# A change to a kernel

A Trainium2 kernel in raw Bass. Each change is traced through the code before it is run; then its result is given, and at the end why.

## The inputs

From the reference program:

~~~python
kernel_name = 'mk_recurrent_d1_jaxref_r8_1aa4d4'
_drawn_inputs = setup_inputs
def setup_inputs(seed: int=0):
    np.random.seed(seed)
    _w = jnp.asarray
    def _L0_attn_setup():
        import jax, jax.numpy as jnp
        import numpy as np
        DIM = 128
        DIM_HEADS = 128
        HEADS = 8
        DHEAD = DIM_HEADS // HEADS
        EPS = 1e-06
        def _l2norm(t, axis=-1):
            n = jnp.sqrt(jnp.sum(t * t, axis=axis, keepdims=True))
            return t / jnp.maximum(n, 1e-12)
        key = jax.random.key(seed)
        k1, k2, k3 = jax.random.split(key, 3)
        x = jax.random.normal(k1, (8, 512, DIM), dtype=jnp.float32)
        norm_weight = jnp.ones((DIM,), dtype=jnp.float32)
        w_qkv = jax.random.normal(k2, (3 * DIM_HEADS, DIM), dtype=jnp.float32) * (1.0 / np.sqrt(DIM))
        temperature = jnp.zeros((HEADS, 1, 1), dtype=jnp.float32)
        w_out = jax.random.normal(k3, (DIM, DIM_HEADS), dtype=jnp.float32) * (1.0 / np.sqrt(DIM_HEADS))
        return {'x': x, 'norm_weight': norm_weight, 'w_qkv': w_qkv, 'temperature': temperature, 'w_out': w_out}
    _L0_attn_in = _L0_attn_setup()
    def _L0_ffn_setup():
        import jax, jax.numpy as jnp
        import numpy as np
        B, S, D, E, F = (2, 256, 128, 8, 512)
        key = jax.random.key(seed)
        ks = jax.random.split(key, 4)
        return {'hidden_states': jax.random.normal(ks[0], (B, S, D), dtype=jnp.float32), 'Wr': jax.random.normal(ks[1], (D, E), dtype=jnp.float32) * (1.0 / np.sqrt(D)), 'W1': jax.random.normal(ks[2], (E, D, F), dtype=jnp.float32) * (1.0 / np.sqrt(D)), 'b1': jnp.zeros((E, F), dtype=jnp.float32), 'W2': jax.random.normal(ks[3], (E, F, D), dtype=jnp.float32) * (1.0 / np.sqrt(F)), 'b2': jnp.zeros((E, D), dtype=jnp.float32)}
    _L0_ffn_in = _L0_ffn_setup()
    _d = {'L0_attn_x': _L0_attn_in['x'], 'L0_attn_norm_weight': _L0_attn_in['norm_weight'], 'L0_attn_w_qkv': _L0_attn_in['w_qkv'], 'L0_attn_temperature': _L0_attn_in['temperature'], 'L0_attn_w_out': _L0_attn_in['w_out'], 'L0_ffn_Wr': _L0_ffn_in['Wr'], 'L0_ffn_W1': _L0_ffn_in['W1'], 'L0_ffn_b1': _L0_ffn_in['b1'], 'L0_ffn_W2': _L0_ffn_in['W2'], 'L0_ffn_b2': _L0_ffn_in['b2']}
    _x0 = _d['L0_attn_x']
    _d['L0_attn_x'] = jax.random.normal(jax.random.fold_in(jax.random.key(seed), 1), (2, 1024, 128), dtype=_x0.dtype)
    del _x0
    return _d
def setup_inputs(seed=0):
    import zlib
    import numpy as np
    out = dict(_drawn_inputs(seed))
    spreads = {'L0_attn_norm_weight': (1.0, 0.6),
     'L0_attn_temperature': (0.0, 2.0),
     'L0_ffn_b1': (0.0, 0.8),
     'L0_ffn_b2': (0.0, 0.8)}
    factors = {}
    for name, (base, spread) in spreads.items():
        noise = np.random.default_rng([zlib.crc32(name.encode()), seed]).standard_normal(out[name].shape)
        drawn = base * np.exp(spread * noise) if base else spread * noise
        out[name] = jnp.asarray(drawn.astype(out[name].dtype))
    for name, factor in factors.items():
        out[name] = (out[name] * factor).astype(out[name].dtype)
    return out
~~~

## The kernel

This version passes the check below. Parts that the changes do not touch are left out, as marked.

~~~python
import math
from contextlib import ExitStack, nullcontext
import concourse.bass as bass
from concourse import mybir
F32 = mybir.dt.float32
F32R = mybir.dt.float32r
BF16 = mybir.dt.bfloat16
F16 = mybir.dt.float16
I32 = mybir.dt.int32
ALU = mybir.AluOpType
ACT = mybir.ActivationFunctionType
AX_X = mybir.AxisListType.X
At = bass.IndirectOffsetOnAxis
P = 128
NB = 2
NJ = 16
JB = NJ // NB
T = P * NJ
E = 8
F = 512
FC = F // P
DH = 16
SHIFT = P.bit_length() - 1
NT = T // P + E - 1
SURE = T // P + 1
# ... lines 26 to 33 stand in the diff
WARM_RANK = 6
XC = 4
LG = 32
LAST_TURNS = SURE - 1
SHIFTED, RSTD, RA, RB, HALF_P = range(P, P + 5)
ROW = P + 8
# ... lines 40 to 42 left out
OUTSIDE = 1e30
# ... lines 44 to 52 stand in the diff
    x_v = x.rearrange("b (p j) d -> b p j d", p=P)
    out_v = out.rearrange("b n d -> (b n) d")
    rows = nc.dram_tensor("token_rows", (T, ROW), F32).ap()
    rows_v = rows.rearrange("(b p j) r -> b p j r", b=NB, p=P)
    rows_b = rows.rearrange("(b n) r -> b n r", b=NB)
    with ExitStack() as ctx:
        def sb(name, shape, dt=F32):
            return ctx.enter_context(nc.sbuf_tensor(name, shape, dt))
        def bank(name):
            return ctx.enter_context(nc.psum_tensor(name, [P, 512], F32))
        def sem(name):
            return ctx.enter_context(nc.semaphore(name))
# ... lines 65 to 67 left out
        before = sb("before", [P, P], BF16)
        head_gap = sb("head_gap", [P, P])
        head_rows = sb("head_rows", [E, P])
# ... lines 71 to 77 stand in the diff
        warm_row = sb("warm_row", [P, F], BF16)
        xe = sb("xe", [P, NJ, P])
        scal = sb("scal", [P, NJ, ROW - P])
# ... lines 81 to 83 left out
        nw = sb("nw", [P, P])
# ... lines 85 to 93 stand in the diff
        root = sb("root", [P, 2, NJ])
# ... lines 95 to 108 left out
        psum_e = sb("psum_e", [P, NJ])
        rfac = sb("rfac", [P, NJ])
        tiles_i = sb("tiles_i", [P, 2, E], I32)
        ee = sb("ee", [P, E, E])
        base = sb("base", [P, E])
# ... lines 114 to 123 left out
        late = sb("late", [P, NT])
        from_row = sb("from_row", [P, NT], I32)
# ... lines 126 to 134 stand in the diff
        gq = sb("gq", [P, NB, P])
        junk = sb("junk", [P, 2 * NB, P])
        n2 = sb("n2", [P, 2, NB])
        ni = sb("ni", [P, 2, NB])
        nt_ = sb("nt_", [P, 2, NB])
        simT = sb("simT", [P, NB, P])
        etemp = sb("etemp", [P, 1])
# ... lines 142 to 144 left out
        prob = sb("prob", [P, NB, P])
        psumA = sb("psumA", [P, NB])
        pinv = sb("pinv", [P, NB])
        att = sb("att", [P, NB, P])
        mid = sb("mid", [P, NB, P])
        mat_hi = sb("mat_hi", [P, NB * P], F32R)
        mat_lo = sb("mat_lo", [P, NB * P], F32R)
        xg = sb("xg", [P, NT, ROW])
        sg = sb("sg", [P, NT, P])
        xns = [sb(f"xns{i}", [P, P]) for i in range(2)]
# ... lines 155 to 163 stand in the diff
        banks = [bank(f"bank{i}") for i in range(8)]
        hT_ps, xT_ps, y_ps, s_ps = banks[4:6], banks[6:8], (banks[0], banks[3]), banks[1:3]
# ... lines 166 to 169 left out
        wmean_ps, temp_ps = banks[6][:, 0:E], banks[6][:, E:E + 1]
        slots_ps = banks[6][:, 0:NT]
        wT_ps = banks[7]
        gram_ps = banks[3][:, 0:NB * P].rearrange("p (b c) -> p b c", b=NB)
        gq_ps = banks[0][:, 0:NB * P].rearrange("p (b c) -> p b c", b=NB)
        nat_ps = [banks[1 + i][:, 0:NB * P].rearrange("p (b c) -> p b c", b=NB) for i in range(2)]
        simT_ps = banks[3][:, 0:NB * P].rearrange("p (b c) -> p b c", b=NB)
        sim_ps = banks[1][:, 0:NB * P].rearrange("p (b c) -> p b c", b=NB)
        b1_ps = banks[4][:, 0:FC * NT].rearrange("p (c t) -> p c t", c=FC)
        mid_ps = banks[3][:, 0:NB * P].rearrange("p (b c) -> p b c", b=NB)
        mat_ps = banks[2][:, 0:NB * P]
# ... lines 181 to 189 stand in the diff
        late_result_out = [sem(f"late_result_out{k}") for k in range(SURE, NT)]
        pool_step, dve_step = sem("pool_step"), sem("dve_step")
        warm_ready, ident_ready, const_ready = sem("warm_ready"), sem("ident_ready"), sem("const_ready")
        warm_row_ready, ln2_ready = sem("warm_row_ready"), sem("ln2_ready")
# ... lines 194 to 202 left out
        in_tile_ready, in_slot_ready, slots_done = sem("in_tile_ready"), sem("in_slot_ready"), sem("slots_done")
        norms_ready, half_ready = sem("norms_ready"), sem("half_ready")
        from_ready, to_ready, tables_ready = sem("from_ready"), sem("to_ready"), sem("tables_ready")
        b1t_done, b1t_ready = sem("b1t_done"), sem("b1t_ready")
        wn_ready, wT_done, wT_ready, temp_done = sem("wn_ready"), sem("wT_done"), sem("wT_ready"), sem("temp_done")
        gram_done, gram_ready, gq_done, gq_ready = sem("gram_done"), sem("gram_ready"), sem("gq_done"), sem("gq_ready")
        nat_done, n2_ready = sem("nat_done"), sem("n2_ready")
        nln_ready, nroot_ready, etemp_ready = sem("nln_ready"), sem("nroot_ready"), sem("etemp_ready")
        simT_done, simT_ready, sim_done = sem("simT_done"), sem("simT_ready"), sem("sim_done")
        sim_ready, prob_ready, att_ready = sem("sim_ready"), sem("prob_ready"), sem("att_ready")
# ... lines 213 to 243 stand in the diff
            sp.dma_start(wout[:], w_out).then_inc(att_w_in, 16)
# ... lines 245 to 283 stand in the diff
            steps = [0]
            def link(ins):
                steps[0] += 1
                ins.then_inc(pool_step, 1)
                pool.wait_ge(pool_step, steps[0])
            g = nc.gpsimd
            link(g.memset(ones[:], 1.0))
# ... lines 291 to 296 stand in the diff
                            pattern=[[1, P]], channel_multiplier=-1)
# ... lines 298 to 304 stand in the diff
            g.affine_select(out=earlier_e[:], in_=earlier_e[:], compare_op=ALU.is_gt, fill=0.0, base=0,
                            pattern=[[1, E], [-1, E]], channel_multiplier=0)
# ... lines 307 to 317 left out
            g.tensor_tensor(wn[:], wqkv[:], nw[:].unsqueeze(1).to_broadcast([P, 3, P]), ALU.mult).then_inc(wn_ready, 1)
# ... lines 319 to 326 left out
            last.then_inc(norms_ready, 1)
            for j in XR_POOL:
# ... lines 329 to 335 stand in the diff
                    used = count_used(mybir.EngineType.Pool)
# ... lines 337 to 350 stand in the diff
            steps = [0]
            def link(ins):
                steps[0] += 1
                ins.then_inc(dve_step, 1)
                dve.wait_ge(dve_step, steps[0])
            def mark(ins):
                steps[0] += 1
                ins.then_inc(dve_step, 1)
                return steps[0]
# ... lines 360 to 366 stand in the diff
            def means(g4):
# ... lines 368 to 370 left out
            for g4 in range(XC):
                dve.wait_ge(x_in[g4], 16)
# ... lines 373 to 406 left out
            v.scalar_tensor_tensor(out=shift[:], in0=mv[:, :, 0].unsqueeze(1).to_broadcast([P, 2, NJ]), scalar=-1.0,
                                   in1=rs[:], op0=ALU.mult, op1=ALU.mult).then_inc(shift_ready, 1)
# ... lines 409 to 418 left out
            base_at = mark(v.tensor_scalar(tiles_i[:, 0, :], total_ps, float(P - 1), None, ALU.add))
            dve.wait_ge(expo_ready, 1)
# ... lines 421 to 430 stand in the diff
            after(rank_at)
            with nc.allow_low_precision(reason="sums of whole numbers below 2**24, and int32 holds them"):
# ... lines 433 to 461 left out
            slots_of(2)
# ... lines 463 to 485 stand in the diff
                    last = v.scalar_tensor_tensor(out=junk[:, i * NB + b, :], in0=nat_ps[i][:, b, :], scalar=1.0, in1=wn[:, i, :],
# ... lines 487 to 492 stand in the diff
            link(v.tensor_tensor(nt_[:], nt_[:], n2[:], ALU.mult))
            link(v.scalar_tensor_tensor(out=ni[:], in0=nt_[:], scalar=1.5, in1=ni[:], op0=ALU.add, op1=ALU.mult))
            dve.wait_ge(simT_done, 1)
            for b in range(NB):
                last = v.tensor_scalar(simT[:, b, :], simT_ps[:, b, :], ni[:, 1, b:b + 1], None, ALU.mult)
# ... lines 498 to 528 stand in the diff
                v.tensor_tensor(lo[:], kept[:], hi[:], ALU.subtract).then_inc(xT_split, 1)
            def attention(k):
                dve.wait_ge(s0_ready, k + 1)
                row = xg[:, bass.ds(k, 1), :].rearrange("p a r -> p (a r)")
# ... lines 533 to 546 stand in the diff
                dve.wait_ge(q_done, k + 1)
# ... lines 548 to 550 left out
                v.scalar_tensor_tensor(out=us[:], in0=qs[k % RING][:], scalar=half_p, in1=acc, op0=ALU.mult,
                                       op1=ALU.mult).then_inc(u_done, 1)
            def add_x(k):
                row = xg[:, bass.ds(k, 1), :].rearrange("p a r -> p (a r)")
                dve.wait_ge(u_done, k + 1)
                v.tensor_tensor(row[:, 0:P], us[:], row[:, 0:P], ALU.add).then_inc(o_ready, 1)
            def turn(i, odd):
                def on(k):
# ... lines 559 to 565 stand in the diff
                    for k in attention_of(i - 1):
                        attention(k)
                    if on(i - 2):
                        gate(i - 2, odd)
                    for k in attention_of(i - 1):
                        times_attention(k)
                        add_x(k)
# ... lines 573 to 596 stand in the diff
                a.activation(lgT[:, first * P:stop * P], lgT_ps[first][:, first * P:stop * P], ACT.Copy
                             ).then_inc(lgT_ready, stop - first)
            for g4 in range(XC):
                act.wait_ge(xT_tok_done, g4 + 1)
                a.activation(xT[:, g4 * F:(g4 + 1) * F], banks[g4][:], ACT.Copy).then_inc(xT_tok_ready, 1)
            keep_logits(0, XC - 1)
            keep_logits(XC - 1, XC)
            act.wait_ge(var_ready, 1)
# ... lines 605 to 634 stand in the diff
                a.activation(xns[odd][:], xg[:, k, 0:P], ACT.Identity, bias=xg[:, k, SHIFTED:SHIFTED + 1],
                             scale=xg[:, k, RSTD:RSTD + 1]).then_inc(xn_ready, 1)
# ... lines 637 to 641 left out
            def gelu(k, odd, chunks):
                act.wait_ge(hT_done, k + 1)
# ... lines 644 to 646 left out
                                        bias=b1t[:, c, k:k + 1])
# ... lines 648 to 656 stand in the diff
                if i + 3 < NT:
# ... lines 658 to 665 left out
            def turn(i, odd):
                def on(k):
                    return 0 <= k < NT
                for k in attention_of(i - 1):
                    with if_used(act, used, k):
                        attention(k)
                if on(i + 3) and i + 3 not in NORM_DVE:
                    with if_used(act, used, i + 3):
                        normalise(i + 3, 1 - odd)
                if on(i):
                    with if_used(act, used, i):
                        gelu(i, odd, range(FC // 2))
                if on(i - 2):
                    with if_used(act, used, i - 2):
                        tanh(i - 2, odd)
# ... lines 681 to 703 stand in the diff
                if i < LAST_TURNS:
# ... lines 705 to 708 left out
        def _(pe):
            t = nc.tensor
            def keep_warm(count, bank):
                for _ in range(count):
                    t.matmul(bank[:], ones_bf[:], warm_row[:], start=True, stop=True)
# ... lines 714 to 722 left out
            def transposes(g4):
                pe.wait_ge(x_in[g4], 16)
                for j in range(g4 * 4, g4 * 4 + 4):
                    last = t.transpose(banks[g4][:, (j % 4) * P:(j % 4 + 1) * P], xe[:, j, :], ident[:])
                last.then_inc(xT_tok_done, 1)
# ... lines 728 to 734 left out
            def logits(g4):
                pe.wait_ge(lgT_ready, g4 + 1)
                last = t.transpose(banks[4][:, g4 * P:(g4 + 1) * P], lgT[:, g4 * P:(g4 + 1) * P], ident[:])
                if g4 == XC - 1:
# ... lines 739 to 748 stand in the diff
            logits_T(3)
# ... lines 750 to 754 left out
            t.transpose(wT_ps[:, 2 * P:3 * P], wout[:], ident[:]).then_inc(wT_done, 1)
            pe.wait_ge(const_ready, 1)
            t.matmul(temp_ps, head_rows[:], temp[:], start=True, stop=True).then_inc(temp_done, 1)
# ... lines 758 to 779 left out
            for c in range(1, NG):
                last = t.matmul(rank4[:, c:, :, :], ones_bf[:],
                                group[:, 0:NG - c, :].unsqueeze(2).to_broadcast([P, NG - c, GJ, E]),
# ... lines 783 to 788 stand in the diff
                if j % GJ == 0:
                    pe.wait_ge(in_slot_ready, j // GJ + 1)
# ... lines 791 to 816 stand in the diff
                    last = t.transpose(sim_ps[:, b, :], simT[:, b, :], ident[:])
                last.then_inc(sim_done, 1)
            def middle():
                pe.wait_ge(att_ready, 1)
                for b in range(NB):
                    last = t.matmul(mid_ps[:, b, :], att[:, b, :], wout_T, start=True, stop=True)
                last.then_inc(mid_done, 1)
            def matrices():
                pe.wait_ge(mid_ready, 1)
                for b in range(NB):
# ... lines 827 to 836 stand in the diff
                else:
                    pe.wait_ge(xn_ready, k + 1 - sum(n < k for n in NORM_DVE))
                wait_kept(k - 2)
# ... lines 840 to 849 stand in the diff
                need(pe, s_ready, k - 1)
                pe.wait_ge(xT_split, k + 1)
                hi, lo = xT_hi[k % RING], xT_lo[k % RING]
                t.matmul(s_ps[k % 2][:, 0:NB * P], hi[:], mat_hi[:], start=True, stop=False)
# ... lines 854 to 864 stand in the diff
                    return 0 <= k < NT
                if on(i + 2):
                    with if_used(pe, used, i + 2):
                        transpose_x(i + 2, odd)
                if on(i + 1):
                    with if_used(pe, used, i + 1):
                        product1(i + 1, 1 - odd)
                with if_used(pe, used, i - 1):
                    for k in attention_of(i):
# ... lines 874 to 892 stand in the diff
# ... lines 893 to 911 left out
~~~

## The check

Each version is built for the chip and then run in the instruction-level simulator with its race detector on. The run must end, and the outputs must be finite and agree with the reference within bounds. A version can fail by a data race, a semaphore race, a deadlock, NaN or inf, wrong values, a read of memory that it has not written, or a refusal by the build. The simulator fills memory that was never written with NaN and refuses most reads of bytes that still belong to an earlier tile.

## Change 1, to the kernel above

~~~diff
--- before.py
+++ after.py
@@ -26,8 +26,7 @@
 RING = 4
 XT_RING = 6
 FLIGHT = 4
-EARLY = 2
-NORM_DVE = (2, 3, 4)
+NORM_DVE = (1, 2, 3, 4)
 MAT_TURN = 2
 WARM_UP = 18
 WARM_X = 6
@@ -44,9 +43,13 @@
 NOWHERE = 4 * T
 GJ = 4
 NG = NJ // GJ
-XR_POOL = (3, 5, 7, 9, 11, 13)
-W2_FIRST = 3
+XR_POOL = (3, 5, 7, 9, 11, 13, 15)
+SCAL_AFTER = 4
+FIRST_LOAD = 4
+PART = 32
+PARTS = 2 * PART + E
 WARM_LOOP = 3
+WARM_GRAM = 2
 def attention_of(turn):
     return [k for k in range(NT) if max(k + 1, MAT_TURN + k // 2) == turn]
 def build(nc, x, norm_w, w_qkv, temperature, w_out, w_r, w1, b1, w2, b2, out):
@@ -71,7 +74,9 @@
         slot_iota = sb("slot_iota", [P, P, GJ], F16)
         tile_iota = sb("tile_iota", [P, NT, NJ], F16)
         tile_start = sb("tile_start", [P, NT])
-        own_e = sb("own_e", [E, 1])
+        own_i = sb("own_i", [P, 1], I32)
+        own_m = sb("own_m", [P, 1], I32)
+        own_e = sb("own_e", [P, 1])
         rev_e = sb("rev_e", [P, E])
         earlier_e = sb("earlier_e", [P, E, E])
         id1 = sb("id1", [P, NJ], F16)
@@ -85,9 +90,13 @@
         wn = sb("wn", [P, 3, P])
         temp = sb("temp", [E, 1])
         wr = sb("wr", [P, E])
+        w1s = sb("w1s", [P, E * F])
         w2s = sb("w2s", [P, E * F])
         b1s = sb("b1s", [E, F])
-        b2r = [sb(f"b2r{i}", [P, P]) for i in range(RING)]
+        b2f = sb("b2f", [P, P])
+        b2d = sb("b2d", [P, P])
+        b2m = sb("b2m", [P, P], BF16)
+        b2p = sb("b2p", [P, P], BF16)
         stats = sb("stats", [P, NJ, 6])
         mv = sb("mv", [P, NJ, 2])
         v12 = sb("v12", [P, 2, NJ])
@@ -126,9 +135,9 @@
         to_row = sb("to_row", [P, NT], I32)
         et = sb("et", [P, NT, E - 1])
         ef = sb("ef", [P, NT])
-        of_e = sb("of_e", [E, NT])
-        e128_at = sb("e128_at", [1, NT + 1], I32)
-        e512_at = sb("e512_at", [1, NT + 1], I32)
+        of_e = sb("of_e", [PARTS, NT])
+        of_b = sb("of_b", [PARTS, NT], BF16)
+        e512_at = sb("e512_at", [1, 1 + NT], I32)
         b1t = sb("b1t", [P, FC, NT])
         wT = sb("wT", [P, 3 * P])
         gram = sb("gram", [P, NB, P])
@@ -155,9 +164,7 @@
         xTs = [sb(f"xTs{i}", [P, P]) for i in range(XT_RING)]
         xT_hi = [sb(f"xT_hi{i}", [P, P], F32R) for i in range(RING)]
         xT_lo = [sb(f"xT_lo{i}", [P, P], F32R) for i in range(RING)]
-        w1r = [sb(f"w1r{i}", [P, F]) for i in range(RING)]
         gs = [sb(f"gs{i}", [P, F]) for i in range(2)]
-        zs = [sb(f"zs{i}", [P, P]) for i in range(2)]
         th = [sb(f"th{i}", [P, P]) for i in range(2)]
         qs = [sb(f"qs{i}", [P, P]) for i in range(RING)]
         us = sb("us", [P, P])
@@ -181,9 +188,8 @@
         x_in = [sem(f"x_in{i}") for i in range(NJ // 4)]
         att_w_in = sem("att_w_in")
         wr_in = sem("wr_in")
-        w1_in = [sem(f"w1_in{i}") for i in range(RING)]
-        w2_in, b1_in = sem("w2_in"), sem("b1_in")
-        b2_in = [sem(f"b2_in{i}") for i in range(RING)]
+        w1_in, w2_in, b1_in, b2_in = sem("w1_in"), sem("w2_in"), sem("b1_in"), sem("b2_in")
+        b2_zero, own_ready, b2_ready = sem("b2_zero"), sem("own_ready"), sem("b2_ready")
         rows_out = sem("rows_out")
         row_in = [sem(f"row_in{i}") for i in range(FLIGHT)]
         result_out = sem("result_out")
@@ -213,31 +219,28 @@
         mid_done, mid_ready, mat_done = sem("mid_done"), sem("mid_ready"), sem("mat_done")
         xn_ready, xT_done, xT_ready = sem("xn_ready"), sem("xT_done"), sem("xT_ready")
         xT_split, mat_split = sem("xT_split"), sem("mat_split")
-        xT_early = sem("xT_early")
         xn_dve = sem("xn_dve")
         hT_done, gelu_ready = sem("hT_done"), sem("gelu_ready")
         s_done, s0_ready, s_ready = sem("s_done"), sem("s0_ready"), sem("s_ready")
-        y_done, z_ready, tanh_ready = sem("y_done"), sem("z_ready"), sem("tanh_ready")
+        y_done, tanh_ready = sem("y_done"), sem("tanh_ready")
         q_done, u_done, o_ready = sem("q_done"), sem("u_done"), sem("o_ready")
         def need(eng, semaphore, value):
             if value > 0:
                 eng.wait_ge(semaphore, value)
-        b2_v = b2.rearrange("e d -> (e d)")
-        w1_v = w1.rearrange("e d f -> (e d) f")
-        def offsets(engine, table, most, first=0, stop=NT + 1):
+        def offsets(first, stop):
             return nc.values_load_multi_w_load_instructions(
-                table[0:1, first:stop], engines=[engine], min_val=0, max_val=most,
+                e512_at[0:1, first:stop], engines=[mybir.EngineType.PE], min_val=0, max_val=(E - 1) * F,
                 skip_runtime_bounds_check_because="an expert is 0 to 7 by its construction")[1]
         def count_used(engine):
             return nc.values_load_multi_w_load_instructions(
-                e128_at[0:1, NT:NT + 1], engines=[engine], min_val=0, max_val=NT,
+                e512_at[0:1, 0:1], engines=[engine], min_val=0, max_val=NT,
                 skip_runtime_bounds_check_because="it is 16 to 23 by its construction")[1][0]
         def if_used(eng, used, k):
             return nullcontext() if k < SURE else eng.If(used > k)
-        block = ctx.enter_context(nc.Block())
+        block = ctx.enter_context(nc.Block(no_gpsimd_drain=True))
         @block.sync
         def _(sp):
-            for i in range(0, XC, 2):
+            for i in (0, 2, 3):
                 j = i * 4 % JB
                 sp.dma_start(xe[:, i * 4:(i + 1) * 4, :], x_v[i * 4 // JB, :, j:j + 4, :]).then_inc(x_in[i], 16)
             sp.dma_start(wqkv[:], w_qkv.rearrange("(s o) c -> o s c", s=3)).then_inc(att_w_in, 16)
@@ -245,39 +248,22 @@
             sp.dma_start(nw[:], norm_w.partition_broadcast(P)).then_inc(att_w_in, 16)
             sp.dma_start(temp[:], temperature.rearrange("h a b -> h (a b)")).then_inc(att_w_in, 16)
             sp.dma_start(b1s[:], b1).then_inc(b1_in, 16)
-            sp.dma_start(rows_b[0, :, 0:P], x[0]).then_inc(rows_out, 16)
-            def load_w2(e):
-                sp.dma_start(w2s[:, e * F:(e + 1) * F].rearrange("f (c d) -> f c d", c=FC),
-                             w2[e].rearrange("(c f) d -> f c d", c=FC)).then_inc(w2_in, 16)
-            for e in range(W2_FIRST):
-                load_w2(e)
-            sp.wait_ge(norms_ready, 1)
-            sp.wait_ge(half_ready, 1)
+            sp.wait_ge(b2_zero, 1)
+            for i in range(3):
+                sp.dma_start(b2f[i * PART:i * PART + E, :], b2).then_inc(b2_in, 16)
             for b in range(NB):
-                sp.dma_start(rows_v[b, :, :, P:ROW], scal[:, b * JB:(b + 1) * JB, :]).then_inc(rows_out, 16)
-            for e in range(W2_FIRST, E):
-                load_w2(e)
+                sp.dma_start(rows_b[b, :, 0:P], x[b]).then_inc(rows_out, 16)
+            sp.dma_start(w1s[:].rearrange("d (e f) -> d e f", e=E), w1.rearrange("e d f -> d e f")).then_inc(w1_in, 16)
+            sp.dma_start(w2s[:].rearrange("f (e c d) -> f e c d", e=E, c=FC),
+                         w2.rearrange("e (c f) d -> f e c d", c=FC)).then_inc(w2_in, 16)
             sp.wait_ge(tables_ready, 1)
-            row_off = offsets(mybir.EngineType.SP, e128_at, (E - 1) * P, 0, RING)
-            def load_w1(k):
-                sp.dma_start(w1r[k % RING][:], w1_v[bass.ds(row_off[k], P), :]).then_inc(w1_in[k % RING], 16)
-            def load_b2(k):
-                sp.dma_start(b2r[k % RING][:], b2_v[bass.ds(row_off[k], P)].partition_broadcast(P)
-                             ).then_inc(b2_in[k % RING], 16)
-            for k in range(RING):
-                load_w1(k)
-            for k in range(RING):
-                load_b2(k)
-            row_off += offsets(mybir.EngineType.SP, e128_at, (E - 1) * P, RING, NT + 1)
-            for k in range(RING, NT):
-                with if_used(sp, row_off[NT], k):
-                    sp.wait_ge(hT_done, k - RING + 1)
-                    load_w1(k)
-                    sp.wait_ge(z_ready, k - RING + 1)
-                    load_b2(k)
-            for k in reversed(range(SURE, NT)):
-                with if_used(sp, row_off[NT], k):
-                    sp.wait_ge(late_result_out[k - SURE], 16)
+            used = count_used(mybir.EngineType.SP)
+            def wait_late(k):
+                if k < NT:
+                    with if_used(sp, used, k):
+                        wait_late(k + 1)
+                        sp.wait_ge(late_result_out[k - SURE], 16)
+            wait_late(SURE)
             sp.wait_ge(result_out, 16 * SURE)
         @block.gpsimd
         def _(pool):
@@ -291,6 +277,7 @@
             g.affine_select(out=ident[:], in_=ones[:], compare_op=ALU.is_equal, fill=0.0, base=0,
                             pattern=[[-1, P]], channel_multiplier=1).then_inc(ident_ready, 1)
             g.memset(wrc[:, E:LG], 0.0).then_inc(wrc_zero, 1)
+            g.iota(own_i[:], [[0, 1]], base=0, channel_multiplier=1).then_inc(own_ready, 1)
             g.memset(scal[:], 0.0)
             g.memset(ln2[:], math.log(2.0)).then_inc(ln2_ready, 1)
             g.affine_select(out=before[:], in_=ones[:], compare_op=ALU.is_gt, fill=0.0, base=0,
@@ -298,7 +285,6 @@
             g.iota(slot_iota[:], [[1, P], [0, GJ]], base=0, channel_multiplier=0, allow_small_or_imprecise_dtypes=True)
             g.iota(tile_iota[:], [[1, NT], [0, NJ]], base=0, channel_multiplier=0, allow_small_or_imprecise_dtypes=True)
             g.iota(tile_start[:], [[1, NT]], base=0, channel_multiplier=0, allow_small_or_imprecise_dtypes=True)
-            g.iota(own_e[:], [[0, 1]], base=0, channel_multiplier=1, allow_small_or_imprecise_dtypes=True)
             g.iota(rev_e[:], [[-1, E]], base=E, channel_multiplier=0, allow_small_or_imprecise_dtypes=True)
             g.iota(id1[:], [[T // NB, NB], [1, JB]], base=1, channel_multiplier=JB, allow_small_or_imprecise_dtypes=True)
             link(g.memset(earlier_e[:], 1.0))
@@ -329,7 +315,6 @@
                 g.tensor_scalar(xr[:, j, :], xe[:, j, :], rs[:, 1, j:j + 1], shift[:, 1, j:j + 1],
                                 ALU.mult, ALU.add).then_inc(xr_pool, 1)
             pool.wait_ge(rows_out, 16 * 2 * NB)
-            pool.wait_ge(from_ready, 1)
             for k in range(NT):
                 if k == FLIGHT:
                     pool.wait_ge(tables_ready, 1)
@@ -337,14 +322,17 @@
                 with nullcontext() if k < SURE else if_used(pool, used, k):
                     if k >= FLIGHT:
                         pool.wait_ge(row_in[k % FLIGHT], 16 * (k // FLIGHT))
-                    g.indirect_dma_start(xg[:, k, :], None, rows, At(ap=from_row[:, k:k + 1], axis=0)
-                                         ).then_inc(row_in[k % FLIGHT], 16)
+                    gather = g.indirect_dma_start(xg[:, k, :], None, rows, At(ap=from_row[:, k:k + 1], axis=0))
+                    if k == 0:
+                        gather.wait_op(from_ready, 1, "sem-ge")
+                    gather.then_inc(row_in[k % FLIGHT], 16)
             pool.wait_ge(to_ready, 1)
             for k in range(NT):
                 with if_used(pool, used, k):
-                    g.indirect_dma_start(out_v, At(ap=to_row[:, k:k + 1], axis=0), xg[:, k, 0:P], None,
-                                         bounds_check=T - 1, oob_is_err=False
-                                         ).wait_op(o_ready, k + 1, "sem-ge").then_inc(result_out if k < SURE else late_result_out[k - SURE], 16)
+                    scatter = g.indirect_dma_start(out_v, At(ap=to_row[:, k:k + 1], axis=0), xg[:, k, 0:P], None,
+                                                   bounds_check=T - 1, oob_is_err=False)
+                    scatter.wait_op(o_ready, k + 1, "sem-ge")
+                    scatter.then_inc(result_out if k < SURE else late_result_out[k - SURE], 16)
         @block.vector
         def _(dve):
             v = nc.vector
@@ -360,7 +348,11 @@
             def after(count):
                 dve.wait_ge(dve_step, count)
             v.memset(ones_bf[:], 1.0).then_inc(warm_ready, 1)
+            v.memset(b2f[:], 0.0).then_inc(b2_zero, 1)
             v.memset(warm_row[:], 0.0).then_inc(warm_row_ready, 1)
+            dve.wait_ge(own_ready, 1)
+            link(v.tensor_scalar(own_m[:], own_i[:], PART - 1, None, ALU.bitwise_and))
+            v.tensor_copy(own_e[:], own_m[:])
             dve.wait_ge(wmean_done, 1)
             v.scalar_tensor_tensor(out=wrc[:, 0:E], in0=wmean_ps, scalar=-1.0 / P, in1=wr[:],
                                    op0=ALU.mult, op1=ALU.add).then_inc(wrc_ready, 1)
@@ -421,10 +413,10 @@
             p_at = mark(v.tensor_reduce(psum_e[:], expo[:], AX_X, ALU.add))
             after(base_at)
             base_at = mark(v.tensor_scalar(tiles_i[:, 1, :], tiles_i[:, 0, :], SHIFT, None, ALU.arith_shift_right))
+            after(p_at)
+            v.reciprocal(scal[:, :, HALF_P - P], psum_e[:]).then_inc(half_ready, 1)
             dve.wait_ge(rank_done, 1)
             rank_at = mark(v.tensor_tensor(rank[:], rank_ps, chosen[:], ALU.mult))
-            after(p_at)
-            v.reciprocal(scal[:, :, HALF_P - P], psum_e[:]).then_inc(half_ready, 1)
             after(base_at)
             base_at = mark(v.tensor_tensor(ee[:], earlier_e[:], tiles_i[:, 1, :].unsqueeze(1).to_broadcast([P, E, E]),
                                            ALU.mult))
@@ -463,23 +455,6 @@
             slots_of(3)
             et_at = mark(v.tensor_tensor(et[:], base[:, 1:E].unsqueeze(1).to_broadcast([P, NT, E - 1]),
                                          tile_start[:].unsqueeze(2).to_broadcast([P, NT, E - 1]), ALU.is_le))
-            dve.wait_ge(slots_done, 1)
-            v.tensor_scalar(from_row[:], slots_ps, -1.0, 0.0, ALU.add, ALU.max).then_inc(from_ready, 1)
-            after(et_at)
-            et_at = mark(v.tensor_reduce(ef[:], et[:], AX_X, ALU.add))
-            late_at = mark(v.tensor_scalar(late[:], slots_ps, 0.0, float(NOWHERE), ALU.is_equal, ALU.mult))
-            after(et_at)
-            v.tensor_scalar(e128_at[:, 0:NT], ef[0:1, :], float(P), None, ALU.mult)
-            v.tensor_scalar(e512_at[:, 0:NT], ef[0:1, :], float(F), None, ALU.mult)
-            with nc.allow_low_precision(reason="a sum of small whole numbers, and int32 holds it"):
-                v.tensor_reduce(e128_at[:, NT:], tiles_i[0:1, 1, :], AX_X, ALU.add)
-                v.tensor_reduce(e512_at[:, NT:], tiles_i[0:1, 1, :], AX_X, ALU.add)
-            v.tensor_scalar(of_e[:], ef[0:E, :], own_e[:, 0:1], None, ALU.is_equal).then_inc(tables_ready, 1)
-            after(late_at)
-            v.scalar_tensor_tensor(out=to_row[:], in0=slots_ps, scalar=-1.0, in1=late[:], op0=ALU.add, op1=ALU.add
-                                   ).then_inc(to_ready, 1)
-            dve.wait_ge(tables_ready, 1)
-            used = count_used(mybir.EngineType.DVE)
             for i in range(2):
                 dve.wait_ge(nat_done, i + 1)
                 for b in range(NB):
@@ -487,6 +462,19 @@
                                                   op0=ALU.mult, op1=ALU.mult, accum_out=n2[:, i, b:b + 1])
             link(last)
             v.tensor_scalar(n2[:], n2[:], NORM_FLOOR * NORM_FLOOR, None, ALU.max).then_inc(n2_ready, 1)
+            dve.wait_ge(slots_done, 1)
+            v.tensor_scalar(from_row[:], slots_ps, -1.0, 0.0, ALU.add, ALU.max).then_inc(from_ready, 1)
+            after(et_at)
+            et_at = mark(v.tensor_reduce(ef[:], et[:], AX_X, ALU.add))
+            late_at = mark(v.tensor_scalar(late[:], slots_ps, 0.0, float(NOWHERE), ALU.is_equal, ALU.mult))
+            with nc.allow_low_precision(reason="a sum of small whole numbers, and int32 holds it"):
+                v.tensor_reduce(e512_at[:, 0:1], tiles_i[0:1, 1, :], AX_X, ALU.add)
+            after(et_at)
+            v.tensor_scalar(e512_at[:, 1:], ef[0:1, :], float(F), None, ALU.mult)
+            v.tensor_scalar(of_e[:], ef[0:PARTS, :], own_e[0:PARTS, 0:1], None, ALU.is_equal).then_inc(tables_ready, 1)
+            after(late_at)
+            v.scalar_tensor_tensor(out=to_row[:], in0=slots_ps, scalar=-1.0, in1=late[:], op0=ALU.add, op1=ALU.add
+                                   ).then_inc(to_ready, 1)
             dve.wait_ge(n2_ready, 1)
             dve.wait_ge(nroot_ready, 1)
             link(v.scalar_tensor_tensor(out=nt_[:], in0=ni[:], scalar=-0.5, in1=ni[:], op0=ALU.mult, op1=ALU.mult))
@@ -498,31 +486,42 @@
             last.then_inc(simT_ready, 1)
             dve.wait_ge(etemp_ready, 1)
             link(v.tensor_scalar(qscale[:], ni[:, 0, :], etemp[:, 0:1], -1.0, ALU.mult, ALU.mult))
+            dve.wait_ge(tables_ready, 1)
+            used = count_used(mybir.EngineType.DVE)
             dve.wait_ge(sim_done, 1)
             for b in range(NB):
                 last = v.scalar_tensor_tensor(out=sim[:, b, :], in0=sim_ps[:, b, :], scalar=qscale[:, b:b + 1],
                                               in1=head_gap[:], op0=ALU.mult, op1=ALU.add)
             link(last)
             v.tensor_reduce(smin[:], sim[:], AX_X, ALU.min).then_inc(sim_ready, 1)
-            dve.wait_ge(prob_ready, 1)
-            link(v.reciprocal(pinv[:], psumA[:]))
-            for b in range(NB):
-                last = v.tensor_scalar(att[:, b, :], prob[:, b, :], pinv[:, b:b + 1], None, ALU.mult)
-            last.then_inc(att_ready, 1)
+            def weights():
+                dve.wait_ge(prob_ready, 1)
+                link(v.reciprocal(pinv[:], psumA[:]))
+                for b in range(NB):
+                    last = v.tensor_scalar(att[:, b, :], prob[:, b, :], pinv[:, b:b + 1], None, ALU.mult)
+                last.then_inc(att_ready, 1)
+            def biases():
+                dve.wait_ge(b2_in, 48)
+                link(v.tensor_copy(b2p[0:PARTS, :], b2f[0:PARTS, :]))
+                link(v.tensor_tensor(b2d[0:PARTS, :], b2f[0:PARTS, :], b2p[0:PARTS, :], ALU.subtract))
+                v.tensor_copy(b2p[PART:2 * PART, :], b2d[PART:2 * PART, :])
+                with nc.allow_low_precision(reason="the middle 8 of 24 bits; what is left goes into the last part"):
+                    link(v.tensor_copy(b2m[2 * PART:PARTS, :], b2d[2 * PART:PARTS, :]))
+                with nc.allow_low_precision(reason="the last 8 of 24 bits, and bf16 holds them"):
+                    v.tensor_tensor(b2p[2 * PART:PARTS, :], b2d[2 * PART:PARTS, :], b2m[2 * PART:PARTS, :], ALU.subtract)
+                v.tensor_copy(of_b[:], of_e[:]).then_inc(b2_ready, 1)
             def keep_xT(k):
                 dve.wait_ge(xT_done, k + 1)
                 need(dve, hT_done, k - XT_RING + 1)
+                need(dve, xT_split, k - XT_RING + 1)
                 v.tensor_copy(xTs[k % XT_RING][:], xT_ps[k % 2][:, 0:P]).then_inc(xT_ready, 1)
             def normalise(k):
                 dve.wait_ge(row_in[k % FLIGHT], 16 * (k // FLIGHT + 1))
-                dve.wait_ge(xT_done, k - 1)
+                need(dve, xT_done, k - 1)
                 v.tensor_scalar(xns[k % 2][:], xg[:, k, 0:P], xg[:, k, RSTD:RSTD + 1], xg[:, k, SHIFTED:SHIFTED + 1],
                                 ALU.mult, ALU.add).then_inc(xn_dve, 1)
             def split_xT(k):
-                if k < EARLY:
-                    dve.wait_ge(xT_early, k + 1)
-                else:
-                    dve.wait_ge(xT_ready, k + 1 - EARLY)
+                dve.wait_ge(xT_ready, k + 1)
                 need(dve, s_done, k - RING + 1)
                 kept, hi, lo = xTs[k % XT_RING], xT_hi[k % RING], xT_lo[k % RING]
                 link(v.tensor_copy(hi[:], kept[:]))
@@ -533,14 +532,10 @@
                 acc = sg[:, bass.ds(k, 1), :].rearrange("p a r -> p (a r)")
                 v.scalar_tensor_tensor(out=acc, in0=s_ps[k % 2][:, P:2 * P], scalar=row[:, RB:RB + 1], in1=acc,
                                        op0=ALU.mult, op1=ALU.add).then_inc(s_ready, 1)
-            def ffn_out(k, odd):
-                dve.wait_ge(y_done, k + 1)
-                dve.wait_ge(b2_in[k % RING], 16 * (k // RING + 1))
-                v.tensor_tensor(zs[odd][:], y_ps[odd][:, 0:P], b2r[k % RING][:], ALU.add).then_inc(z_ready, 1)
             def gate(k, odd):
                 dve.wait_ge(tanh_ready, k + 1)
                 need(dve, u_done, k - RING + 1)
-                v.scalar_tensor_tensor(out=qs[k % RING][:], in0=th[odd][:], scalar=1.0, in1=zs[odd][:],
+                v.scalar_tensor_tensor(out=qs[k % RING][:], in0=th[odd][:], scalar=1.0, in1=y_ps[odd][:, 0:P],
                                        op0=ALU.add, op1=ALU.mult).then_inc(q_done, 1)
             def times_attention(k):
                 acc = sg[:, bass.ds(k, 1), :].rearrange("p a r -> p (a r)")
@@ -559,7 +554,7 @@
                     return 0 <= k < NT
                 if i + 3 in NORM_DVE:
                     normalise(i + 3)
-                if EARLY <= i + 2 < NT:
+                if on(i + 2):
                     with if_used(dve, used, i + 2):
                         keep_xT(i + 2)
                 with if_used(dve, used, i - 2):
@@ -573,24 +568,26 @@
                 for k in attention_of(i + 2):
                     with if_used(dve, used, k):
                         split_xT(k)
-                if on(i - 1):
-                    with if_used(dve, used, i - 1):
-                        ffn_out(i - 1, 1 - odd)
+            keep_xT(0)
+            normalise(1)
+            weights()
+            keep_xT(1)
+            dve.wait_ge(mid_done, 1)
+            v.tensor_copy(mid[:], mid_ps).then_inc(mid_ready, 1)
+            biases()
             normalise(2)
             turn(0, 0)
+            turn(1, 1)
             dve.wait_ge(mat_done, 1)
             link(v.tensor_copy(mat_hi[:], mat_ps))
             v.tensor_tensor(mat_lo[:], mat_ps, mat_hi[:], ALU.subtract).then_inc(mat_split, 1)
-            for i in range(1, NT + 2):
+            for i in range(2, NT + 2):
                 turn(i, i % 2)
         @block.scalar
         def _(act):
             a = nc.scalar
             act.dma_start(wr[:], w_r).then_inc(wr_in, 16)
-            for i in range(1, XC, 2):
-                j = i * 4 % JB
-                act.dma_start(xe[:, i * 4:(i + 1) * 4, :], x_v[i * 4 // JB, :, j:j + 4, :]).then_inc(x_in[i], 16)
-            act.dma_start(rows_b[1, :, 0:P], x[1]).then_inc(rows_out, 16)
+            act.dma_start(xe[:, 4:8, :], x_v[0, :, 4:8, :]).then_inc(x_in[1], 16)
             a.preload_act_table_set("natural_log_exp_and_others")
             def keep_logits(first, stop):
                 act.wait_ge(lgT_done, stop)
@@ -605,30 +602,35 @@
             a.activation(root[:], v12[:], ACT.Ln).then_inc(ln_ready, 1)
             act.wait_ge(ln_ready, 1)
             a.activation(root[:], root[:], ACT.Exp, scale=-0.5).then_inc(root_ready, 1)
+            act.wait_ge(wT_done, 1)
+            a.activation(wT[:], wT_ps[:, 0:3 * P], ACT.Copy).then_inc(wT_ready, 1)
+            act.wait_ge(temp_done, 1)
+            a.activation(etemp[:], temp_ps, ACT.Exp).then_inc(etemp_ready, 1)
             act.wait_ge(rs_ready, 1)
             act.wait_ge(shift_ready, 1)
             for j in range(NJ):
                 if j not in XR_POOL:
                     a.activation(xr[:, j, :], xe[:, j, :], ACT.Identity, bias=shift[:, 1, j:j + 1],
                                  scale=rs[:, 1, j:j + 1]).then_inc(xr_act, 1)
-                if j == 1:
+                if j == 0:
                     act.wait_ge(below_ready, 1)
                     act.wait_ge(ln2_ready, 1)
                     a.activation(expo[:], below[:], ACT.Exp, bias=ln2[:, 0:1]).then_inc(expo_ready, 1)
-            act.wait_ge(wT_done, 1)
-            a.activation(wT[:], wT_ps[:, 0:3 * P], ACT.Copy).then_inc(wT_ready, 1)
-            act.wait_ge(temp_done, 1)
-            a.activation(etemp[:], temp_ps, ACT.Exp).then_inc(etemp_ready, 1)
+                if j == SCAL_AFTER:
+                    act.wait_ge(norms_ready, 1)
+                    act.wait_ge(half_ready, 1)
+                    for b in range(NB):
+                        act.dma_start(rows_v[b, :, :, P:ROW], scal[:, b * JB:(b + 1) * JB, :]).then_inc(rows_out, 16)
             act.wait_ge(gram_done, 1)
             a.activation(gram[:], gram_ps, ACT.Copy).then_inc(gram_ready, 1)
+            act.wait_ge(n2_ready, 1)
+            a.activation(ni[:], n2[:], ACT.Ln).then_inc(nln_ready, 1)
+            act.wait_ge(nln_ready, 1)
+            a.activation(ni[:], ni[:], ACT.Exp, scale=-0.5).then_inc(nroot_ready, 1)
             act.wait_ge(gq_done, 1)
             a.activation(gq[:], gq_ps, ACT.Copy).then_inc(gq_ready, 1)
             act.wait_ge(b1t_done, 1)
             a.activation(b1t[:], b1_ps, ACT.Copy).then_inc(b1t_ready, 1)
-            act.wait_ge(n2_ready, 1)
-            a.activation(ni[:], n2[:], ACT.Ln).then_inc(nln_ready, 1)
-            act.wait_ge(nln_ready, 1)
-            a.activation(ni[:], ni[:], ACT.Exp, scale=-0.5).then_inc(nroot_ready, 1)
             def normalise(k, odd):
                 act.wait_ge(row_in[k % FLIGHT], 16 * (k // FLIGHT + 1))
                 need(act, xT_done, k - 1)
@@ -648,9 +650,9 @@
                 if c == FC - 1:
                     last.then_inc(gelu_ready, 1)
             def tanh(k, odd):
-                act.wait_ge(z_ready, k + 1)
+                act.wait_ge(y_done, k + 1)
                 need(act, q_done, k - 1)
-                a.activation(th[odd][:], zs[odd][:], ACT.Tanh,
+                a.activation(th[odd][:], y_ps[odd][:, 0:P], ACT.Tanh,
                              scale=xg[:, bass.ds(k, 1), HALF_P:HALF_P + 1].rearrange("p a r -> p (a r)")
                              ).then_inc(tanh_ready, 1)
             def last_turn(i, odd):
@@ -681,23 +683,15 @@
                 if on(i):
                     with if_used(act, used, i):
                         gelu(i, odd, range(FC // 2, FC))
-            def keep_early(k):
-                act.wait_ge(xT_done, k + 1)
-                a.activation(xTs[k][:], xT_ps[k % 2][:, 0:P], ACT.Copy).then_inc(xT_early, 1)
             act.wait_ge(tables_ready, 1)
             used = count_used(mybir.EngineType.Activation)
             normalise(0, 0)
-            normalise(1, 1)
-            keep_early(0)
-            keep_early(1)
             act.wait_ge(sim_ready, 1)
             for b in range(NB):
                 last = a.activation(prob[:, b, :], sim[:, b, :], ACT.Exp, bias=smin[:, b:b + 1], scale=-1.0,
                                     accum_out=psumA[:, b:b + 1])
             last.then_inc(prob_ready, 1)
             a.preload_act_table_set("gelu_and_others")
-            act.wait_ge(mid_done, 1)
-            a.activation(mid[:], mid_ps, ACT.Copy).then_inc(mid_ready, 1)
             act.wait_ge(b1t_ready, 1)
             turn(0, 0)
             for i in range(1, NT + 2):
@@ -739,10 +733,10 @@
                     last.then_inc(logits_done, 1)
             transposes(0)
             transposes(1)
-            transposes(2)
             pe.wait_ge(wrc_ready, 1)
             pe.wait_ge(wrc_zero, 1)
             logits_T(0)
+            transposes(2)
             logits_T(1)
             transposes(3)
             logits_T(2)
@@ -783,6 +777,13 @@
                                 start=False, stop=(c == NG - 1), skip_group_check=True)
             last.then_inc(rank_done, 1)
             grams()
+            pe.wait_ge(warm_row_ready, 1)
+            keep_warm(WARM_GRAM, banks[5])
+            wq_T, wk_T, wout_T = wT[:, 0:P], wT[:, P:2 * P], wT[:, 2 * P:3 * P]
+            pe.wait_ge(wT_ready, 1)
+            pe.wait_ge(gram_ready, 1)
+            for i, w_T in enumerate((wq_T, wk_T)):
+                t.matmul(nat_ps[i], w_T, gram[:], start=True, stop=True).then_inc(nat_done, 1)
             pe.wait_ge(etemp_ready, 1)
             pe.wait_ge(in_tile_ready, 1)
             for j in range(NJ):
@@ -791,26 +792,17 @@
                 last = t.matmul(slots_ps, in_slot[:, j // GJ, :, j % GJ], tagged[:, :, j], start=(j == 0),
                                 stop=(j == NJ - 1))
             last.then_inc(slots_done, 1)
-            wq_T, wk_T, wout_T = wT[:, 0:P], wT[:, P:2 * P], wT[:, 2 * P:3 * P]
-            pe.wait_ge(wT_ready, 1)
-            pe.wait_ge(gram_ready, 1)
             for b in range(NB):
                 last = t.matmul(gq_ps[:, b, :], gram[:, b, :], wq_T, start=True, stop=True)
             last.then_inc(gq_done, 1)
-            for i, w_T in enumerate((wq_T, wk_T)):
-                t.matmul(nat_ps[i], w_T, gram[:], start=True, stop=True).then_inc(nat_done, 1)
             pe.wait_ge(gq_ready, 1)
             t.matmul(simT_ps, wk_T, gq[:], start=True, stop=True).then_inc(simT_done, 1)
             pe.wait_ge(b1_in, 16)
             pe.wait_ge(tables_ready, 1)
             for c in range(FC):
-                last = t.matmul(b1_ps[:, c, :], b1s[:, c * P:(c + 1) * P], of_e[:], start=True, stop=True)
+                last = t.matmul(b1_ps[:, c, :], b1s[:, c * P:(c + 1) * P], of_e[0:E, :], start=True, stop=True)
             last.then_inc(b1t_done, 1)
-            w_off = offsets(mybir.EngineType.PE, e512_at, (E - 1) * F)
-            used = w_off[NT]
-            pe.wait_ge(warm_row_ready, 1)
             keep_warm(WARM_LOOP, banks[5])
-            pe.wait_ge(to_ready, 1)
             def similarities():
                 pe.wait_ge(simT_ready, 1)
                 for b in range(NB):
@@ -827,10 +819,8 @@
                     last = t.matmul(mat_ps[:, b * P:(b + 1) * P], wn[:, 2, :], mid[:, b, :], start=True, stop=True)
                 last.then_inc(mat_done, 1)
             def wait_kept(k):
-                if 0 <= k < EARLY:
-                    pe.wait_ge(xT_early, k + 1)
-                elif k >= EARLY:
-                    pe.wait_ge(xT_ready, k + 1 - EARLY)
+                if k >= 0:
+                    pe.wait_ge(xT_ready, k + 1)
             def transpose_x(k, odd):
                 if k in NORM_DVE:
                     pe.wait_ge(xn_dve, NORM_DVE.index(k) + 1)
@@ -840,10 +830,9 @@
                 t.transpose(xT_ps[odd][:, 0:P], xns[odd][:], ident[:]).then_inc(xT_done, 1)
             def product1(k, odd):
                 wait_kept(k)
-                pe.wait_ge(w1_in[k % RING], 16 * (k // RING + 1))
                 need(pe, gelu_ready, k - 1)
                 for c in range(FC):
-                    last = t.matmul(hT_ps[odd][:, c * P:(c + 1) * P], w1r[k % RING][:, c * P:(c + 1) * P],
+                    last = t.matmul(hT_ps[odd][:, c * P:(c + 1) * P], w1s[:, bass.ds(w_off[k] + c * P, P)],
                                     xTs[k % XT_RING][:], start=True, stop=True)
                 last.then_inc(hT_done, 1)
             def attention(k):
@@ -854,11 +843,13 @@
                 t.matmul(s_ps[k % 2][:, 0:NB * P], hi[:], mat_lo[:], start=False, stop=False)
                 t.matmul(s_ps[k % 2][:, 0:NB * P], lo[:], mat_hi[:], start=False, stop=True).then_inc(s_done, 1)
             def product2(k, odd):
+                need(pe, q_done, k - 1)
+                t.matmul(y_ps[odd][:, 0:P], of_b[:, k:k + 1].to_broadcast([PARTS, P]), b2p[0:PARTS, :],
+                         start=True, stop=False)
                 pe.wait_ge(gelu_ready, k + 1)
-                need(pe, z_ready, k - 1)
                 for c in range(FC):
                     last = t.matmul(y_ps[odd][:, 0:P], gs[odd][:, c * P:(c + 1) * P],
-                                    w2s[:, bass.ds(w_off[k] + c * P, P)], start=(c == 0), stop=(c == FC - 1))
+                                    w2s[:, bass.ds(w_off[k] + c * P, P)], start=False, stop=(c == FC - 1))
                 last.then_inc(y_done, 1)
             def turn(i, odd):
                 def on(k):
@@ -874,19 +865,24 @@
                         attention(k)
                     if on(i - 1):
                         product2(i - 1, 1 - odd)
+            similarities()
+            pe.wait_ge(to_ready, 1)
+            used, *w_off = offsets(0, 1 + FIRST_LOAD)
             transpose_x(0, 0)
+            pe.wait_ge(b1t_ready, 1)
+            pe.wait_ge(w1_in, 16)
+            product1(0, 0)
             transpose_x(1, 1)
-            similarities()
-            pe.wait_ge(b1t_ready, 1)
-            product1(0, 0)
+            middle()
             product1(1, 1)
-            middle()
+            w_off += offsets(1 + FIRST_LOAD, 1 + NT)
+            transpose_x(2, 0)
+            pe.wait_ge(w2_in, 16)
+            pe.wait_ge(b2_ready, 1)
+            turn(1, 1)
             matrices()
-            transpose_x(2, 0)
-            pe.wait_ge(w2_in, 16 * E)
-            for i in range(1, NT + 1):
-                if i == MAT_TURN:
-                    pe.wait_ge(mat_split, 1)
+            pe.wait_ge(mat_split, 1)
+            for i in range(MAT_TURN, NT + 1):
                 turn(i, i % 2)
 _INS = ['L0_attn_x', 'L0_attn_norm_weight', 'L0_attn_w_qkv', 'L0_attn_temperature', 'L0_attn_w_out',
         'L0_ffn_Wr', 'L0_ffn_W1', 'L0_ffn_b1', 'L0_ffn_W2', 'L0_ffn_b2']
~~~

### Trace

1. The diff, in order.
- Constants: `EARLY` and `W2_FIRST` go, `NORM_DVE` gains 1, `XR_POOL` gains 15, PART=32, PARTS=72.
- Buffers: `own_i`, `own_m`, `own_e` [P,1], `w1s`, `b2f`, `b2d`, `b2m`, `b2p`, `of_e`/`of_b` [72,NT], one table `e512_at` [1,24]. Gone: `w1r`, `b2r`, `zs`.
- Semaphores: single `w1_in`, `w2_in`, `b2_in`, new `b2_zero`, `own_ready`, `b2_ready`. Gone: `xT_early`, `z_ready`.
- SP: whole weight loads, three b2 loads, nested late waits. Block: `no_gpsimd_drain=True`.
- Pool: `own_i` iota, the `from_ready` wait moved onto gather 0.
- DVE: part masks, `half_ready` before the rank read, norms before tables, `weights`, `biases`, all `keep_xT`, `mid`.
- ACT: wT and etemp earlier, scal DMAs after j=4, norm roots before gq, tanh from PSUM.
- PE: nat products before slots, warm matmuls in bank 5, b2 as a matmul, a new prologue.

2. DMA counts. `rows_out` gets two x copies from SP and two scal copies from ACT: 4×16 = 64, and Pool waits `16 * 2 * NB` = 64. `x_in[1]` comes from ACT with j=4, b=0, as the old loop gave. `w1_in` and `w2_in` each carry one DMA and are awaited at 16. `b2_in` carries three and is awaited only at 48, the full total, so no partial fill can satisfy it.

3. Is every byte of `b2f[0:72]` written before use? DVE memsets all 128 rows, increments `b2_zero`, and SP waits for it before loading rows 0-7, 32-39, 64-71. `biases` waits 48. Rows 8-31 and 40-63 remain zero.

4. The split of b2: b2p = bf16(b2f), b2d = b2f − b2p, both linked. Rows 32-63 become bf16(b2d). In rows 64-71, b2m = bf16(b2d), linked, then b2p = b2d − b2m. The three groups hold high, middle and low parts, whose sum is b2. Both SBUF inputs of the last subtraction start at partition 64, one quadrant. The partition starts are 0, 32 and 64.

5. Selector: `own_m` = p & 31 through int32 bitwise_and, which the Trainium skill's page on DVE scalar operands calls exact in raw-bit mode. Rows 32 and 64 give expert 0; rows 8-31 give 8-31, never an expert. `of_b` is exact in bf16. The y group has `start=True` only on the bias matmul, then four with `start=False`, the last stopping. K=72, M=128, N=128 is legal.

6. Table: column 0 is the count, 1..23 are offsets of at most 3584. `offsets(0, 5)` gives used plus 4 offsets and `offsets(5, 24)` gives 19, total 23. The first two product1 calls use indices 0 and 1; the rest come after the second load. `tables_ready` follows both table writes on DVE, and PE waits for it before the b1 matmuls.

7. Is there a cycle in the early part? ACT now waits `wT_done` and `temp_done` before xr; PE issues both before rank and needs only logits, weights and constants in the printed lines. At j=0 ACT gives expo; DVE needs it for p_at, then gives `half_ready`, no longer behind `rank_done`. At j=4 ACT passes. grams, gram, nat, n2, roots, slots, gq follow: DVE waits nat before slots_done and PE issues nat before slots. ACT does the roots before gq, needing only `n2_ready`. No cycle among the printed lines.

8. Prologue. DVE `keep_xT(0)` follows PE transpose 0, which needs ACT `normalise(0)`; product1(0) gets `xT_ready` 1. `normalise(1)` gives `xn_dve` 1 and PE waits index 0 + 1 = 1. `weights` needs prob, after ACT's normalise 0. `keep_xT(1)` needs xT_done 2, issued before `middle`; mid_done precedes product1(1). normalise(2) gives 2, turn(0) gives 3 and keeps x 2; PE `transpose_x(2, 0)` needs 2. turn(1) on DVE normalises 4: row_in[0] ≥ 32 and xT_done ≥ 3. `keep_xT(3)` needs xT_done 4, given in PE turn(1) before mat_done.

9. Middle and last trips. `transpose_x(5)` waits xn_ready ≥ 5+1−4 = 2, ACT's tiles 0 and 5. product2(2) needs q_done 1, from DVE turn(2), behind tanh(0) and y_done 1. `keep_xT(6)` needs hT_done 1 and xT_split 1, both given. For k=22 the same distances hold inside the `used` conditions. gate(k) follows tanh(k), so q_done covers both readers of y before PE reuses the bank.

10. Bank reuse. y_ps[0] is bank 0: gq was read before `gq_ready`, which PE awaits. y_ps[1] is bank 3: mid is read before `mid_ready`, awaited in matrices before turn(2). s_ps[0] is bank 1: sim was read before att_ready. s_ps[1] is bank 2: mat was read before `mat_split`. xT_ps are banks 6 and 7: to_ready and wT_ready cover slots and wT. hT_ps[0] is bank 4 after b1t_ready.

11. Could nat (banks 1, 2) or the warm matmuls (bank 5) overwrite rank before DVE reads it? `half_ready` now precedes the rank read, so gram_ready does not imply that read, and the warm matmuls wait only for `warm_row_ready`. The rank bank's binding and possible waits inside grams are left out. If rank lies in 1, 2 or 5 this could be a race; the printed lines do not show that it does.

12. Gather 0 waits from_ready on its own instruction; gathers 1-3 have no wait of their own but stand behind it. The skill's PSUM page calls the GpSimd queue strict FIFO, so their table reads start behind that wait. Data completion is counted separately by row_in. SP's nested late waits reach each used k, and all earlier results are awaited at 16×16.

13. Space: w1s adds 16 KiB and w1r, b2r, zs free 11 KiB; with the b2 tiles growth is about 6.5 KiB, small.

14. Weighing: no printed line yields a certain fault. The riskiest new access is PE's overwrite of y_ps, now read directly by ACT and DVE, closed by `need(pe, q_done, k - 1)`. The residual doubt is the unseen rank bank. The forecast is a pass, with a race as the alternative.

Verdict before the run: it passes the check (chance of passing: 70 in 100).

### Result

The version was refused by the build.

~~~text
AssertionError: a register-held lhsT / LDWEIGHTS address is not supported with float32 operands
  line 904, in kernel: build(nc, *args)
  line 702, in build: @block.tensor
  line 874, in _: product1(0, 0)
  line 835, in product1: last = t.matmul(hT_ps[odd][:, c * P:(c + 1) * P], w1s[:, bass.ds(w_off[k] + c * P, P)],
~~~

## Why change 1 failed

Another version passed the same check. Against the failing version (the hunks that bear on the fault; one other is left out):

~~~diff
--- before.py
+++ after.py
@@ -90,7 +90,6 @@
         wn = sb("wn", [P, 3, P])
         temp = sb("temp", [E, 1])
         wr = sb("wr", [P, E])
-        w1s = sb("w1s", [P, E * F])
         w2s = sb("w2s", [P, E * F])
         b1s = sb("b1s", [E, F])
         b2f = sb("b2f", [P, P])
@@ -160,6 +159,7 @@
         mat_lo = sb("mat_lo", [P, NB * P], F32R)
         xg = sb("xg", [P, NT, ROW])
         sg = sb("sg", [P, NT, P])
+        w1r = [sb(f"w1r{i}", [P, F]) for i in range(RING)]
         xns = [sb(f"xns{i}", [P, P]) for i in range(2)]
         xTs = [sb(f"xTs{i}", [P, P]) for i in range(XT_RING)]
         xT_hi = [sb(f"xT_hi{i}", [P, P], F32R) for i in range(RING)]
@@ -188,7 +188,8 @@
         x_in = [sem(f"x_in{i}") for i in range(NJ // 4)]
         att_w_in = sem("att_w_in")
         wr_in = sem("wr_in")
-        w1_in, w2_in, b1_in, b2_in = sem("w1_in"), sem("w2_in"), sem("b1_in"), sem("b2_in")
+        w1_in = [sem(f"w1_in{i}") for i in range(RING)]
+        w2_in, b1_in, b2_in = sem("w2_in"), sem("b1_in"), sem("b2_in")
         b2_zero, own_ready, b2_ready = sem("b2_zero"), sem("own_ready"), sem("b2_ready")
         rows_out = sem("rows_out")
         row_in = [sem(f"row_in{i}") for i in range(FLIGHT)]
@@ -227,9 +228,10 @@
         def need(eng, semaphore, value):
             if value > 0:
                 eng.wait_ge(semaphore, value)
-        def offsets(first, stop):
+        w1_v = w1.rearrange("e d (c f) -> (e d c) f", c=FC)
+        def offsets(engine, first, stop):
             return nc.values_load_multi_w_load_instructions(
-                e512_at[0:1, first:stop], engines=[mybir.EngineType.PE], min_val=0, max_val=(E - 1) * F,
+                e512_at[0:1, first:stop], engines=[engine], min_val=0, max_val=(E - 1) * F,
                 skip_runtime_bounds_check_because="an expert is 0 to 7 by its construction")[1]
         def count_used(engine):
             return nc.values_load_multi_w_load_instructions(
@@ -253,11 +255,20 @@
                 sp.dma_start(b2f[i * PART:i * PART + E, :], b2).then_inc(b2_in, 16)
             for b in range(NB):
                 sp.dma_start(rows_b[b, :, 0:P], x[b]).then_inc(rows_out, 16)
-            sp.dma_start(w1s[:].rearrange("d (e f) -> d e f", e=E), w1.rearrange("e d f -> d e f")).then_inc(w1_in, 16)
             sp.dma_start(w2s[:].rearrange("f (e c d) -> f e c d", e=E, c=FC),
                          w2.rearrange("e (c f) d -> f e c d", c=FC)).then_inc(w2_in, 16)
             sp.wait_ge(tables_ready, 1)
-            used = count_used(mybir.EngineType.SP)
+            used, *w_off = offsets(mybir.EngineType.SP, 0, 1 + RING)
+            def load_w1(k):
+                sp.dma_start(w1r[k % RING][:], w1_v[bass.ds(w_off[k], F), :].rearrange("(d c) f -> d (c f)", c=FC)
+                             ).then_inc(w1_in[k % RING], 16)
+            for k in range(RING):
+                load_w1(k)
+            w_off += offsets(mybir.EngineType.SP, 1 + RING, 1 + NT)
+            for k in range(RING, NT):
+                with if_used(sp, used, k):
+                    sp.wait_ge(hT_done, k - RING + 1)
+                    load_w1(k)
             def wait_late(k):
                 if k < NT:
                     with if_used(sp, used, k):
@@ -778,7 +788,7 @@
             last.then_inc(rank_done, 1)
             grams()
             pe.wait_ge(warm_row_ready, 1)
-            keep_warm(WARM_GRAM, banks[5])
+            keep_warm(WARM_GRAM, banks[4])
             wq_T, wk_T, wout_T = wT[:, 0:P], wT[:, P:2 * P], wT[:, 2 * P:3 * P]
             pe.wait_ge(wT_ready, 1)
             pe.wait_ge(gram_ready, 1)
@@ -830,9 +840,10 @@
                 t.transpose(xT_ps[odd][:, 0:P], xns[odd][:], ident[:]).then_inc(xT_done, 1)
             def product1(k, odd):
                 wait_kept(k)
+                pe.wait_ge(w1_in[k % RING], 16 * (k // RING + 1))
                 need(pe, gelu_ready, k - 1)
                 for c in range(FC):
-                    last = t.matmul(hT_ps[odd][:, c * P:(c + 1) * P], w1s[:, bass.ds(w_off[k] + c * P, P)],
+                    last = t.matmul(hT_ps[odd][:, c * P:(c + 1) * P], w1r[k % RING][:, c * P:(c + 1) * P],
                                     xTs[k % XT_RING][:], start=True, stop=True)
                 last.then_inc(hT_done, 1)
             def attention(k):
@@ -867,15 +878,14 @@
                         product2(i - 1, 1 - odd)
             similarities()
             pe.wait_ge(to_ready, 1)
-            used, *w_off = offsets(0, 1 + FIRST_LOAD)
+            used, *w_off = offsets(mybir.EngineType.PE, 0, 1 + FIRST_LOAD)
             transpose_x(0, 0)
             pe.wait_ge(b1t_ready, 1)
-            pe.wait_ge(w1_in, 16)
             product1(0, 0)
             transpose_x(1, 1)
             middle()
             product1(1, 1)
-            w_off += offsets(1 + FIRST_LOAD, 1 + NT)
+            w_off += offsets(mybir.EngineType.PE, 1 + FIRST_LOAD, 1 + NT)
             transpose_x(2, 0)
             pe.wait_ge(w2_in, 16)
             pe.wait_ge(b2_ready, 1)
~~~

The build stops at the first `product1(0, 0)`. Its matmul takes `w1s[:, bass.ds(w_off[k] + c * P, P)]` as second operand, the stationary one. `w_off` holds values loaded from `e512_at`, so the address is known only in a register. `w1s = sb("w1s", [P, E * F])` takes the default `F32`. The message states the rule: "a register-held lhsT / LDWEIGHTS address is not supported with float32 operands". No input value or schedule matters.

The version before the change used `w1r[k % RING]` there, whose address is fixed when the program is built; its register offset stood on the DRAM side of `load_w1`. `product2` slices `w2s` by register too, but as the third operand, the moving one, with `gs[odd]` at a fixed address as stationary. That form stands in both passing versions.

The repair cures the cause: `product1` reads `w1r[k % RING][:, c * P:(c + 1) * P]` again. The expert is picked by SP in `load_w1` through `w1_v[bass.ds(w_off[k], F), :]`. For each expert `w1_v` has 128 × 4 = 512 rows, which matches the multiples of `F` in the table. The per-slot `w1_in` waits and the `hT_done` wait guard the ring.

On a chip. The build refuses this version, so no program exists and nothing reaches a chip.

The trace in hindsight. Step 6 stopped short, though its counts hold. It counted the entries of `e512_at` and assigned indices 0 and 1 to the first `product1` calls, but never asked which operand the register offset enters. Step 5 tested the new bias matmul for legal shapes; the changed `product1` matmul got no such test. That a register slice is legal as stationary operand was left untested. So step 14 was wrong to find no certain fault in the printed lines and to forecast a pass. The printed lines showed the difference: `w1s` second in `product1`, `w2s` third in `product2`, both F32, and a `w1r` slice with no register in the removed line. The refusal itself is a builder rule known from the message.

Step 12 also miscounts: `SURE` is 2048 / 128 + 1 = 17, so SP waits for 16 × 17 = 272, not 16 × 16.

Step 11 raised a possible race of the warm matmuls with rank. The passing version moves them from `banks[5]` to `banks[4]`; its nat products still go to banks 1 and 2. No run shows a race there.

To carry over. When a change replaces a fixed-address float32 matmul operand with a slice at a register-held offset, check whether it is the stationary or the moving operand: this build refuses it as stationary, while `product2` passes with it as moving.
